# A change to a kernel

A Trainium2 kernel in Tile for eight cores. Each change is traced through the code before it is run; then its result is given, and at the end why.

## The inputs

From the reference program:

~~~python
kernel_name = 'mk_seq_postln_d1_jaxref_r4_a902ff'
_drawn_inputs = setup_float32
def setup_float32(seed: int=0):
    np.random.seed(seed)
    _w = jnp.asarray
    def _L0_attn_setup():
        import jax, jax.numpy as jnp
        import numpy as np
        DIM = 256
        N_HEADS = 16
        HEAD_DIM = DIM // N_HEADS
        SCALE = HEAD_DIM ** (-0.5)
        key = jax.random.key(0)
        k1, k2, k3 = jax.random.split(key, 3)
        x = jax.random.normal(k1, (4, 512, DIM), dtype=jnp.float32)
        w_qkv = jax.random.normal(k2, (DIM, 3 * DIM), dtype=jnp.float32) * DIM ** (-0.5)
        w_proj = jax.random.normal(k3, (DIM, DIM), dtype=jnp.float32) * DIM ** (-0.5)
        b_proj = jnp.zeros((DIM,), dtype=jnp.float32)
        return {'x': x, 'w_qkv': w_qkv, 'w_proj': w_proj, 'b_proj': b_proj}
    _L0_attn_in = _L0_attn_setup()
    def _L0_ffn_setup():
        import jax, jax.numpy as jnp
        import numpy as np
        B, C, D = (2, 512, 256)
        I = 512
        E, K = (8, 2)
        CF = 1.25
        key = jax.random.key(0)
        k1, k2, k3, k4 = jax.random.split(key, 4)
        scale = 0.02
        return {'hidden_states': jax.random.normal(k1, (B, C, D), jnp.float32), 'Wg': jax.random.normal(k2, (E, D), jnp.float32) * scale, 'W1': jax.random.normal(k3, (E, D, 2 * I), jnp.float32) * scale, 'W2': jax.random.normal(k4, (E, I, D), jnp.float32) * scale}
    _L0_ffn_in = _L0_ffn_setup()
    _d = {'L0_attn_x': _L0_attn_in['x'], 'L0_attn_w_qkv': _L0_attn_in['w_qkv'], 'L0_attn_w_proj': _L0_attn_in['w_proj'], 'L0_attn_b_proj': _L0_attn_in['b_proj'], 'L0_ffn_Wg': _L0_ffn_in['Wg'], 'L0_ffn_W1': _L0_ffn_in['W1'], 'L0_ffn_W2': _L0_ffn_in['W2']}
    _x0 = _d['L0_attn_x']
    _d['L0_attn_x'] = jax.random.normal(jax.random.fold_in(jax.random.key(0), 1), (32, 512, 256), dtype=_x0.dtype)
    del _x0
    return _d
def setup_float32(seed=0):
    import zlib
    import numpy as np
    out = dict(_drawn_inputs(seed))
    spreads = {'L0_attn_b_proj': (0.0, 0.1)}
    factors = {'L0_ffn_Wg': 3.652, 'L0_ffn_W1': 3.188, 'L0_ffn_W2': 3.181}
    for name, (base, spread) in spreads.items():
        noise = np.random.default_rng([zlib.crc32(name.encode()), seed]).standard_normal(out[name].shape)
        drawn = base * np.exp(spread * noise) if base else spread * noise
        out[name] = jnp.asarray(drawn.astype(out[name].dtype))
    for name, factor in factors.items():
        out[name] = (out[name] * factor).astype(out[name].dtype)
    return out
def setup_inputs():
    return {k: jnp.asarray(v).astype(jnp.bfloat16) for k, v in setup_float32(0).items()}
~~~

## The kernel

This version passes the check below.

~~~python
from concourse import mybir, bass
from concourse.bass import IndirectOffsetOnAxis
from concourse.ap import dram_disjoint_views
from concourse.libnrt import PhysicalAddress
from concourse.replica_groups import get_dma_mask_from_physical, logical_to_physical_core_id
BF = mybir.dt.bfloat16
F32 = mybir.dt.float32
I32 = mybir.dt.int32
U32 = mybir.dt.uint32
AF = mybir.ActivationFunctionType
ALU = mybir.AluOpType
AX = mybir.AxisListType
ET = mybir.EngineType
EPS = 1e-5
NB = 4
NT = 16
NU = 2
UB = NB // NU
UT = NT // NU
R = 512 * UB
R1 = R + 128
NJ = 2 * UT + 7
CAP = 5120
DEN_LO = 1e-24
DEN_HI = 1e33
JA = 6
HP = 400
SYNC = mybir.DependencyInfo(mybir.DependencyClass.Sync, mybir.DependencyReason.DATA)
NOSYNC = mybir.DependencyInfo(mybir.DependencyClass.NoSync, mybir.DependencyReason.DATA)
WHY = "the value is clamped or a count where it is made"
def input_shard_spec():
    return {"L0_attn_x": (("core_a", "core_b", "hbm"), None, None)}
def kernel(tc, ins, outs):
    nc = tc.nc
    x_d = ins["L0_attn_x"]
    wqkv_d = ins["L0_attn_w_qkv"]
    wp_d = ins["L0_attn_w_proj"]
    bp_d = ins["L0_attn_b_proj"]
    wg_d = ins["L0_ffn_Wg"]
    w1_d = ins["L0_ffn_W1"]
    w2_d = ins["L0_ffn_W2"]
    out = outs[0]
    from contextlib import ExitStack
    st = ExitStack()
    cp = st.enter_context(tc.sbuf_pool(name="const", bufs=1))
    ps = st.enter_context(tc.tile_pool(name="ps", bufs=1, space=bass.MemoryType.PSUM))
    dr = st.enter_context(tc.tile_pool(name="dr", bufs=1, space=bass.MemoryType.DRAM))
    def pm(shape, dt=F32):
        return ps.tile(shape, dt, tag="m", bufs=3, name="m")
    V, G, S, P = nc.vector, nc.gpsimd, nc.scalar, nc.tensor
    def rsqrt(out_, var, n, pool):
        hv = pool.tile([128, n], F32, name="hv", bufs=2)
        V.tensor_scalar(hv[:], var, EPS, None, op0=ALU.add)
        sh = pool.tile([128, n], I32, name="sh", bufs=2)
        V.tensor_scalar(sh[:], hv[:].bitcast(I32), 1, None, op0=ALU.arith_shift_right)
        V.tensor_scalar(hv[:], hv[:], -0.5, None, op0=ALU.mult)
        y = pool.tile([128, n], F32, name="yn", bufs=2)
        V.tensor_scalar(y[:].bitcast(I32), sh[:], -1.0, 1597463007.0, op0=ALU.mult, op1=ALU.add)
        for i in range(3):
            t = pool.tile([128, n], F32, name="tn", bufs=2)
            V.tensor_tensor(t[:], y[:], y[:], op=ALU.mult)
            V.tensor_tensor(t[:], t[:], hv[:], op=ALU.mult)
            V.scalar_tensor_tensor(y[:] if i < 2 else out_, t[:], 1.5, y[:], op0=ALU.add, op1=ALU.mult)
    x_sb = [cp.tile([128, 4, 256], BF, name=f"x_sb{b}") for b in range(NB)]
    def load_x(b):
        nc.sync.dma_start(out=x_sb[b][:], in_=x_d[b].rearrange("(t p) d -> p t d", p=128))
    load_x(0)
    wq_raw = cp.tile([128, 2, 768], BF, name="wq_raw")
    nc.scalar.dma_start(out=wq_raw[:], in_=wqkv_d.rearrange("(c p) f -> p c f", p=128))
    for b in range(1, NB):
        load_x(b)
    wp_pad = cp.tile([128, 4, 264], BF, name="wp_pad")
    G.memset(wp_pad[:], 0.0)
    wp_v = wp_d.rearrange("(m q a p r) d -> p q r m a d", m=2, q=2, a=2, p=2)
    wg_raw = cp.tile([8, 256], BF, name="wg_raw")
    brow = cp.tile([1, 8], BF, name="brow")
    bias = cp.tile([128, 256], BF, name="bias")
    bT = cp.tile([128, 2], BF, name="bT")
    for j in range(4):
        for m in range(2):
            nc.scalar.dma_start(out=wp_pad[32 * j:32 * j + 16, 2 * m:2 * m + 2, 0:256], in_=wp_v[j // 2][j % 2][:, m])
    nc.scalar.dma_start(out=wg_raw[:], in_=wg_d[:, :])
    nc.scalar.dma_start(out=bias[:], in_=bp_d[:].unsqueeze(0).to_broadcast([128, 256]))
    nc.scalar.dma_start(out=bT[:], in_=bp_d.rearrange("(c p) -> p c", p=128))
    ident = cp.tile([128, 128], BF, name="ident")
    G.memset(ident[:], 0.0)
    G.affine_select(out=ident[:], in_=ident[:], compare_op=ALU.not_equal, fill=1.0, base=0,
                    pattern=[[-1, 128]], channel_multiplier=1)
    hrow = cp.tile([128, 4], F32, name="hrow")
    for a in range(4):
        V.tensor_reduce(hrow[:, a:a + 1], ident[:].rearrange("p (j a r) -> p j a r", a=4, r=16)[:, :, a, :],
                        axis=AX.XY, op=ALU.add)
    v_aug = [cp.tile([128, 4, 16, 32], BF, name=f"v_aug{b}") for b in range(2)]
    for b in range(2):
        G.memset(v_aug[b][:], 1.0)
    upper = cp.tile([128, 128], BF, name="upper")
    G.memset(upper[:], 0.0)
    G.affine_select(out=upper[:], in_=upper[:], compare_op=ALU.is_ge, fill=1.0, base=0,
                    pattern=[[-1, 128]], channel_multiplier=1)
    ones = cp.tile([128, 128], BF, name="ones")
    V.memset(ones[:], 1.0)
    it = cp.tile([128, 8], I32, name="it")
    G.iota(it[:], pattern=[[-1, 8]], base=8, channel_multiplier=0)
    w8 = cp.tile([128, 8], F32, name="w8")
    V.tensor_copy(w8[:], it[:])
    er = cp.tile([128, 8], F32, name="er")
    V.tensor_scalar(er[:], w8[:], -float(R1), 8.0 * R1, op0=ALU.mult, op1=ALU.add)
    itj = cp.tile([1, NJ], I32, name="itj")
    G.iota(itj[:], pattern=[[1, NJ]], base=0, channel_multiplier=0)
    jt = cp.tile([1, NJ], F32, name="jt")
    V.tensor_copy(jt[:], itj[:])
    itr = cp.tile([128, 8, 8], I32, name="itr")
    G.iota(itr[:], pattern=[[1, 8], [-1, 8]], base=0, channel_multiplier=0)
    tri = cp.tile([128, 8, 8], F32, name="tri")
    V.tensor_scalar(tri[:], itr[:], 0.0, None, op0=ALU.is_gt)
    reset = cp.tile([128, 8, 4], F32, name="reset")
    V.memset(reset[:], 1.0)
    V.memset(reset[:, :, 0:1], 0.0)
    zero8 = cp.tile([128, 8], F32, name="zero8")
    V.memset(zero8[:], 0.0)
    zero = cp.tile([128, 256], BF, name="zero")
    V.memset(zero[:], 0.0)
    x1 = cp.tile([128, NT, 256], BF, name="x1")
    mv = cp.tile([128, NT, 2], F32, name="mv")
    rstd = cp.tile([128, NT], F32, name="rstd")
    lraw = cp.tile([128, NT, 8], F32, name="lraw")
    den = cp.tile([128, 8, 32], F32, name="den")
    oh = [cp.tile([128, NT, 8], F32, name=f"oh{k}") for k in range(2)]
    pos = cp.tile([128, NT, 8], F32, name="pos")
    gt = [cp.tile([128, NT], F32, name=f"gt{k}") for k in range(2)]
    cnt = [cp.tile([128, 8], F32, name=f"cnt{b}") for b in range(NB)]
    tb = [cp.tile([128, 8], F32, name=f"tb{u}") for u in range(NU)]
    wreg = [cp.tile([1, NJ], I32, name=f"wreg{u}") for u in range(NU)]
    rreg = [cp.tile([1, NJ], I32, name=f"rreg{u}") for u in range(NU)]
    hs = cp.tile([128, JA, 2, 512], BF, name="hs")
    wall = cp.tile([128, 8, 3072], BF, name="wall")
    wallf = wall[:].rearrange("p e f -> p (e f)")
    xs_d = [dr.tile([8 * R1 + 128, 256], BF, name=f"xs_d{u}") for u in range(NU)]
    ys_d = [dr.tile([NJ * 128, 256], BF, name=f"ys_d{u}") for u in range(NU)]
    for u in range(NU):
        nc.sync.dma_start(out=xs_d[u][8 * R1:, :], in_=zero[:])
    yviews = [dram_disjoint_views(ys_d[u], NJ) for u in range(NU)]
    wgT = cp.tile([128, 2, 8], BF, name="wgT")
    swg = cp.tile([128, 8], F32, name="swg")
    def setup_proj():
        for c in range(2):
            t = pm([128, 8], BF)
            P.transpose(t[:], wg_raw[:, 128 * c:128 * c + 128], ident[0:8, 0:8])
            V.tensor_copy(wgT[:, c, :], t[:])
        yield 500
        for g in range(4):
            t = pm([128, 2, 128], BF)
            for c in range(2):
                P.transpose(t[:, c, :], wp_pad[:, g, 128 * c:128 * c + 128], ident[:])
            wpT = ap.tile([128, 2, 128], BF, name="wpT", bufs=2)
            V.tensor_copy(wpT[:], t[:])
            yield 500
            t2 = pm([128, 8])
            for c in range(2):
                P.matmul(t2[:], lhsT=wpT[:, c, :], rhs=wgT[:, c, :], start=c == 0, stop=c == 1)
            V.tensor_copy(wp_pad[:, g, 256:264], t2[:])
        yield 500
        t = pm([1, 8])
        for c in range(2):
            P.matmul(t[:], lhsT=bT[:, c:c + 1], rhs=wgT[:, c, :], start=c == 0, stop=c == 1)
        V.tensor_copy(brow[:], t[:])
        t = pm([128, 8])
        for c in range(2):
            P.matmul(t[:], lhsT=ones[:], rhs=wgT[:, c, :], start=c == 0, stop=c == 1)
        V.tensor_copy(swg[:], t[:])
        yield 200
    chain = []
    def chained(i):
        if len(chain) >= 2:
            tc.add_manual_dep(i.ins, chain[-2].ins.name, SYNC, reason="small transfers stay quick")
        chain.append(i)
    def clear_xs(u, tag):
        er_ = rp.tile([1, 8], I32, name="crow", bufs=1)
        V.tensor_tensor(er_[:], er[0:1, :], cnt[u * UB + UB - 1][0:1, :], op=ALU.add)
        for r in nc.values_load_multi_w_load_instructions(er_[:], engines=[ET.SP], min_val=0, max_val=8 * R1 - 128,
                                                          skip_runtime_bounds_check_because=WHY)[1]:
            i = nc.sync.dma_start(out=xs_d[u][bass.ds(r, 128), :], in_=zero[:])
            key = f"scatter{u}{tag}"
            tc.declare_no_dep(i.ins, group=key, reason="no assignment has a slot there")
            tc.add_to_no_dep_group(key, i.ins)
    def load_expert(e):
        for dst, src in ((wall[:, e, 0:2048].rearrange("p (c f) -> p c f", c=2), w1_d[e].rearrange("(c p) f -> p c f", p=128)),
                         (wall[:, e, 2048:3072].rearrange("p (c d) -> p c d", c=4), w2_d[e].rearrange("(c p) d -> p c d", p=128))):
            chained(G.dma_start(out=dst, in_=src))
    T = {}
    def prep_items(b):
        def xt():
            xT = ap.tile([128, 2, 512], BF, name="xT", bufs=3)
            T["xT", b] = xT
            for c in range(2):
                t = pm([128, 512], BF)
                for k in range(4):
                    P.transpose(t[:, 128 * k:128 * k + 128], x_sb[b][:, k, 128 * c:128 * c + 128], ident[:])
                V.tensor_copy(xT[:, c, :], t[:])
                yield 512
        def v(k):
            xT = T["xT", b]
            t = pm([128, 2, 256])
            for s in range(2):
                for c in range(2):
                    P.matmul(t[:, s, :], lhsT=xT[:, c, 128 * (k + s):128 * (k + s) + 128], rhs=wq_raw[:, c, 512:768],
                             start=c == 0, stop=c == 1)
                    yield 256
            V.tensor_copy(v_aug[b % 2][:, k:k + 2, :, 0:16], t[:].rearrange("p s (h r) -> p s h r", r=16))
        def q(m):
            if m == 0:
                T["q", b] = ap.tile([128, 2, 512], BF, name="q", bufs=2)
            t = pm([128, 512])
            for c in range(2):
                P.matmul(t[:], lhsT=wq_raw[:, c, 128 * m:128 * m + 128], rhs=T["xT", b][:, c, :], start=c == 0, stop=c == 1)
                yield 512
            V.tensor_copy(T["q", b][:, m, :], t[:])
        def k(m):
            if m == 0:
                T["k", b] = ap.tile([128, 8, 512], BF, name="k", bufs=2)
            t = pm([128, 512])
            for c in range(2):
                P.matmul(t[:], lhsT=wq_raw[:, c, 256 + 128 * m:384 + 128 * m], rhs=T["xT", b][:, c, :], start=c == 0, stop=c == 1)
                yield 512
            kf = ap.tile([128, 512], BF, name="kf", bufs=2)
            V.tensor_copy(kf[:], t[:])
            for a in range(4):
                V.tensor_scalar(T["k", b][:, 4 * m + a, :], kf[:], hrow[:, a:a + 1], None, op0=ALU.mult)
        return dict(x=xt(), q0=q(0), k0=k(0), v0=v(0), v2=v(2), q1=q(1), k1=k(1))
    def prep_order(d):
        return [d[k] for k in ("x", "q0", "k0", "v0", "v2", "q1", "k1")]
    queue = []
    late = []
    def pump(cols):
        while queue and cols > 0:
            try:
                cols -= next(queue[0])
            except StopIteration:
                queue.pop(0)
    def drain():
        pump(1 << 30)
    def run(*gens):
        for g in gens:
            for _ in g:
                pass
    def prep_guard(b):
        xT = T["xT", b]
        indcol = ap.tile([128, 1], F32, name="indcol")
        V.tensor_reduce(indcol[:], ident[:].rearrange("p (j r) -> p j r", r=32)[:, :, 16], axis=AX.X, op=ALU.add)
        pads = []
        for i in range(2):
            dst = ap.tile([128, 8, 512], BF, name="k", bufs=2)
            for g in range(4):
                m, a = g // 2, g % 2
                w = ap.tile([128, 2, 4, 32], BF, name="wpad", bufs=1)
                V.memset(w[:], 0.0)
                for c in range(2):
                    for j in range(4):
                        h = 256 * i + 128 * m + 64 * (j % 2) + 32 * a + 16 * (j // 2)
                        V.tensor_copy(w[:, c, j, 0:16], wq_raw[:, c, h:h + 16])
                t = pm([128, 512])
                for c in range(2):
                    P.matmul(t[:], lhsT=w[:, c].rearrange("p j r -> p (j r)"), rhs=xT[:, c, :], start=c == 0, stop=c == 1)
                if i == 0:
                    V.tensor_copy(dst[:, g, :], t[:])
                else:
                    V.tensor_scalar(dst[:, g, :], t[:], indcol[:], None, op0=ALU.add)
            pads.append(dst)
        qT, kT = pads
        for qt in range(4):
            mx = ap.tile([128, 16], F32, name="mx", bufs=1)
            for h in range(16):
                g, j = h // 4, h % 4
                t = pm([128, 512])
                P.matmul(t[:], lhsT=qT[32 * j:32 * j + 32, g, 128 * qt:128 * qt + 128],
                         rhs=kT[32 * j:32 * j + 32, g, :], start=True, stop=True)
                V.tensor_reduce(mx[:, h:h + 1], t[:], axis=AX.X, op=ALU.max)
            mm = ap.tile([128, 16, 32], BF, name="mm", bufs=1)
            V.memset(mm[:], 0.0)
            V.tensor_scalar(mm[:, :, 16], mx[:], -1.0, None, op0=ALU.mult)
            t = pm([128, 4, 128], BF)
            for g in range(4):
                P.transpose(t[:, g, :], mm[:, 4 * g:4 * g + 4, :].rearrange("p j r -> p (j r)"), ident[:])
            V.tensor_tensor(qT[:, 0:4, 128 * qt:128 * qt + 128], qT[:, 0:4, 128 * qt:128 * qt + 128], t[:], op=ALU.add)
        T["q", b], T["k", b] = qT, kT
    def attention(b, plan, guard=False):
        pend = None
        def av_step(g, kc, es):
            if kc == 0:
                T["av"] = ps.tile([128, 512], F32, tag="av", bufs=1, name="av")
            av = T["av"]
            for j in range(4):
                P.matmul(av[32 * j:32 * j + 32, :], lhsT=v_aug[b % 2][:, kc, 8 * (g // 2) + 4 * (j % 2) + 2 * (g % 2) + j // 2, :],
                         rhs=es[j // 2][:, j % 2, :], start=kc == 0, stop=kc == 3)
            if kc == 3:
                a = ap.tile([128, 512], F32, name="avs", bufs=5)
                V.tensor_copy(a[:], av[:])
                if b == NB - 1 and g == 3:
                    normalise_here(b, g, a)
                elif b == NB - 1 and g == 2:
                    normalise(b, g, [a])
                elif g % 2 == 0:
                    T["a"] = a
                else:
                    normalise(b, g - 1, [T["a"], a])
        def normalise(b, g, aa):
            dd = dr.tile([8, 512], F32, name="dd", bufs=3)
            for i, a in enumerate(aa):
                nc.sync.dma_start(out=dd[4 * i:4 * i + 4, :], in_=a[16:128:32, :])
            T["dd"] = dd
            n = 64 * len(aa)
            dn = den[0:n, 2 * b + g // 2, :]
            nc.sync.dma_start(out=dn, in_=dd[0:4 * len(aa), :].rearrange("h (a f) -> (h a) f", f=32))
            def rest(after):
                rec = ap.tile([128, 32], F32, name="rec", bufs=3)
                i = V.reciprocal(rec[0:n, :], dn)
                if after is not None:
                    tc.add_manual_dep(i.ins, after.ins.name, NOSYNC, reason="the transfer takes a while")
                rd = dr.tile([8, 512], F32, name="rd", bufs=3)
                nc.sync.dma_start(out=rd[0:4 * len(aa), :].rearrange("h (a f) -> (h a) f", f=32), in_=rec[0:n, :])
                rb = ap.tile([128, 2, 512], F32, name="rb", bufs=1)
                for j in range(4):
                    nc.sync.dma_start(out=rb[32 * j:32 * j + 32, 0:len(aa), :],
                                      in_=rd[0:4 * len(aa), :].rearrange("(i j) q -> j i q", j=4)[j].unsqueeze(0).to_broadcast([32, len(aa), 512]))
                def scale(after):
                    for i, a in enumerate(aa):
                        oT = ap.tile([128, 512], BF, name="oT", bufs=6)
                        m = V.tensor_tensor(oT[:], a[:], rb[:, i, :], op=ALU.mult)
                        if after is not None:
                            tc.add_manual_dep(m.ins, after.ins.name, NOSYNC, reason="the transfer takes a while")
                        T["oT", b, g + i] = oT
                if guard:
                    scale(None)
                else:
                    late.append([4, scale])
            if guard:
                rest(None)
            else:
                late.append([4 if g == 2 and b < NB - 1 else 3, rest])
        def normalise_here(b, g, a):
            dd = T["dd"]
            nc.sync.dma_start(out=dd[4:8, :], in_=a[16:128:32, :])
            nc.sync.dma_start(out=den[64:128, 2 * b + 1, :], in_=dd[4:8, :].rearrange("h (a f) -> (h a) f", f=32))
            rf = pm([128, 512])
            V.stream_shuffle(rf[:], a[:], [16 + i % 16 for i in range(32)])
            for c in range(4):
                V.reciprocal(rf[:, 128 * c:128 * c + 128], rf[:, 128 * c:128 * c + 128])
            oT = ap.tile([128, 512], BF, name="oT", bufs=6)
            V.tensor_tensor(oT[:], a[:], rf[:], op=ALU.mult)
            T["oT", b, g] = oT
        steps = [(g, kc) for g in range(4) for kc in range(4)]
        def scores(g, kc, pr):
            with tc.high_priority(offset=HP):
                sc = ps.tile([128, 2, 512], F32, tag="sc", bufs=2, name="sc")
                for jj in range(2):
                    if guard:
                        rows, gq, gk = slice(32 * (2 * pr + jj), 32 * (2 * pr + jj) + 32), g, g
                    else:
                        rows, gq, gk = slice(64 * jj, 64 * jj + 64), g // 2, 2 * g + pr
                    qk = P.matmul(sc[:, jj, :], lhsT=T["k", b][rows, gk, 128 * kc:128 * kc + 128],
                             rhs=T["q", b][rows, gq, :], start=True, stop=True)
                e = ap.tile([128, 2, 512], BF, name="e", bufs=6)
                S.activation(e[:], sc[:], AF.Exp, scale=0.25)
            return e, qk
        for s, (g, kc) in enumerate(steps):
            queue.extend(plan.get(s, []))
            e0, _ = scores(g, kc, 0)
            pump(700)
            e1, qk = scores(g, kc, 1)
            for item in late:
                item[0] -= 1
            while late and late[0][0] == 0:
                late.pop(0)[1](qk)
            if pend:
                with tc.high_priority(offset=HP):
                    av_step(*pend)
            pend = (g, kc, [e0, e1])
            pump(400)
            if plan.get("drain") == s:
                drain()
        with tc.high_priority(offset=HP):
            av_step(*pend)
    def tail_items(b):
        def residual():
            xb = ap.tile([128, 4, 256], F32, name="xb", bufs=1)
            G.tensor_tensor(xb[:], x_sb[b][:], bias[:].unsqueeze(1).to_broadcast([128, 4, 256]), op=ALU.add)
            T["xb", b] = xb
            yield 0
        def proj(k):
            n = 4 * b + k
            xT = T["xT", b]
            y = pm([128, 264])
            for g in range(4):
                P.matmul(y[:], lhsT=T["oT", b, g][:, 128 * k:128 * k + 128], rhs=wp_pad[:, g, :], start=g == 0, stop=False)
                yield 264
            P.matmul(y[:, 256:264], lhsT=ones[0:1, :], rhs=brow[:], start=False, stop=False)
            for c in range(2):
                P.matmul(y[:, 256:264], lhsT=xT[:, c, 128 * k:128 * k + 128], rhs=wgT[:, c, :], start=False, stop=c == 1)
            yield 100
            z = ap.tile([128, 256], F32, name="z1", bufs=4)
            T["z1", n] = z
            V.tensor_tensor(z[:], y[:, 0:256], T["xb", b][:, k, :], op=ALU.add)
            V.tensor_copy(lraw[:, n, :], y[:, 256:264])
            bn = ap.tile([128, 6], F32, name="bn", bufs=4)
            V.bn_stats(bn[:], z[:])
            V.bn_aggr(mv[:, n, :], bn[:])
            if k == 3:
                sl = slice(4 * b, 4 * b + 4)
                rsqrt(rstd[:, sl], mv[:, sl, 1], 4, ap)
                for n in range(4 * b, 4 * b + 4):
                    V.tensor_scalar(x1[:, n, :], T["z1", n][:], mv[:, n, 0:1], rstd[:, n:n + 1], op0=ALU.subtract, op1=ALU.mult)
        return [residual()] + [proj(k) for k in range(4)]
    def bc(a, n=4):
        return a.unsqueeze(2).to_broadcast([128, n, 8])
    def bce(a, n=4):
        return a.unsqueeze(1).to_broadcast([128, n, 8])
    def t8(name, n=4):
        return rp.tile([128, n, 8], F32, name=name, bufs=1)
    def tn(name, n=4):
        return rp.tile([128, n], F32, name=name, bufs=1)
    def route(b, tag):
        it = route_(b, tag)
        while True:
            with tc.high_priority(offset=HP):
                try:
                    next(it)
                except StopIteration:
                    return
            yield 1 << 20
    def route_(b, tag):
        u, sl = b // UB, slice(4 * b, 4 * b + 4)
        lg = t8("lg")
        V.tensor_tensor(lg[:], bc(mv[:, sl, 0]), bce(swg[:]), op=ALU.mult)
        V.tensor_tensor(lg[:], lraw[:, sl, :], lg[:], op=ALU.subtract)
        V.tensor_tensor(lg[:], lg[:], bc(rstd[:, sl]), op=ALU.mult)
        top = []
        src = lg
        for k in range(2):
            m = tn(f"m{k}")
            V.tensor_reduce(m[:], src[:], axis=AX.X, op=ALU.max)
            eq = t8(f"eq{k}")
            V.tensor_tensor(eq[:], src[:], bc(m[:]), op=ALU.is_equal)
            V.tensor_tensor(eq[:], eq[:], bce(w8[:]), op=ALU.mult)
            c = tn(f"c{k}")
            V.tensor_reduce(c[:], eq[:], axis=AX.X, op=ALU.max)
            V.tensor_tensor(oh[k][:, sl, :], bce(w8[:]), bc(c[:]), op=ALU.is_equal)
            top.append(m)
            if k == 0:
                l2 = t8("l2")
                V.scalar_tensor_tensor(l2[:], oh[0][:, sl, :], -1e30, lg[:], op0=ALU.mult, op1=ALU.add)
                src = l2
        sel = rp.tile([128, 4, 8], BF, name="sel", bufs=1)
        V.tensor_tensor(sel[:], oh[0][:, sl, :], oh[1][:, sl, :], op=ALU.add)
        yield
        pre = pm([128, 2, 4, 8])
        P.matmul(pre[:, 0].rearrange("p t e -> p (t e)"), lhsT=upper[:], rhs=sel[:].rearrange("p t e -> p (t e)"), start=True, stop=True)
        P.matmul(pre[:, 1].rearrange("p t e -> p (t e)"), lhsT=ones[:], rhs=sel[:].rearrange("p t e -> p (t e)"), start=True, stop=True)
        totc = rp.tile([128, 8, 4], F32, name="totc", bufs=1)
        V.tensor_copy(totc[:], pre[:, 1].rearrange("p t e -> p e t"))
        cum = rp.tile([128, 8, 4], F32, name="cum", bufs=1)
        V.tensor_tensor_scan(cum[:].rearrange("p e t -> p (e t)"), reset[:].rearrange("p e t -> p (e t)"),
                             totc[:].rearrange("p e t -> p (e t)"), 0.0, op0=ALU.mult, op1=ALU.add)
        carry = zero8 if b % UB == 0 else cnt[b - 1]
        ps_ = pos[:, sl, :]
        V.tensor_tensor(ps_, cum[:].rearrange("p e t -> p t e"), totc[:].rearrange("p e t -> p t e"), op=ALU.subtract)
        V.tensor_tensor(ps_, ps_, pre[:, 0], op=ALU.add)
        V.tensor_tensor(ps_, ps_, bce(carry[:]), op=ALU.add)
        V.tensor_tensor(cnt[b][:], carry[:], cum[:, :, 3], op=ALU.add)
        slotf = t8("slotf")
        V.tensor_tensor(slotf[:], ps_, bce(er[:]), op=ALU.add)
        slots = []
        for k in range(2):
            w = t8(f"w{k}")
            V.tensor_tensor(w[:], slotf[:], oh[k][:, sl, :], op=ALU.mult)
            sf = tn(f"sf{k}")
            V.tensor_reduce(sf[:], w[:], axis=AX.X, op=ALU.add)
            si = rp.tile([128, 4], U32, name=f"si{k}", bufs=2)
            V.tensor_copy(si[:], sf[:])
            slots.append(si)
        for n in range(4):
            for k in range(2):
                i = G.indirect_dma_start(out=xs_d[u][:, :], out_offset=IndirectOffsetOnAxis(ap=slots[k][:, n:n + 1], axis=0),
                                         in_=x1[:, 4 * b + n, :], in_offset=None)
                key = f"scatter{u}{tag}"
                tc.declare_no_dep(i.ins, group=key, reason="every assignment has a slot of its own")
                tc.add_to_no_dep_group(key, i.ins)
        d = tn("d")
        V.tensor_tensor(d[:], top[1][:], top[0][:], op=ALU.subtract)
        th = tn("th")
        S.activation(th[:], d[:], AF.Tanh, scale=-0.5)
        V.tensor_scalar(gt[0][:, sl], th[:], 0.5, 0.5, op0=ALU.mult, op1=ALU.add)
        V.tensor_scalar(gt[1][:, sl], th[:], -0.5, 0.5, op0=ALU.mult, op1=ALU.add)
    def table(u, tag=""):
        clear_xs(u, tag)
        c = cnt[u * UB + UB - 1]
        ti = rp.tile([128, 8], I32, name="ti", bufs=1)
        V.tensor_scalar(ti[:], c[:], 127.0, None, op0=ALU.add)
        V.tensor_scalar(ti[:], ti[:], 7, None, op0=ALU.arith_shift_right)
        tf = rp.tile([128, 8], F32, name="tf", bufs=1)
        V.tensor_copy(tf[:], ti[:])
        tcum = rp.tile([128, 8], F32, name="tcum", bufs=1)
        V.tensor_tensor_scan(tcum[:], ones[:, 0:8], tf[:], 0.0, op0=ALU.mult, op1=ALU.add)
        ge = rp.tile([1, NJ, 8], F32, name="ge", bufs=1)
        V.tensor_tensor(ge[:], tcum[0:1, :].unsqueeze(1).to_broadcast([1, NJ, 8]),
                        jt[:].unsqueeze(2).to_broadcast([1, NJ, 8]), op=ALU.is_le)
        ef = rp.tile([1, NJ], F32, name="ef", bufs=1)
        V.tensor_reduce(ef[:], ge[:], axis=AX.X, op=ALU.add)
        V.tensor_scalar(ef[:], ef[:], 7.0, None, op0=ALU.min)
        V.tensor_scalar(wreg[u][:], ef[:], 3072.0, None, op0=ALU.mult)
        V.scalar_tensor_tensor(ef[:], ge[:, :, 7], 1000.0, ef[:], op0=ALU.mult, op1=ALU.add)
        V.tensor_tensor(ge[:], ge[:], tf[0:1, :].unsqueeze(1).to_broadcast([1, NJ, 8]), op=ALU.mult)
        bf = rp.tile([1, NJ], F32, name="bf", bufs=1)
        V.tensor_reduce(bf[:], ge[:], axis=AX.X, op=ALU.add)
        V.tensor_tensor(bf[:], jt[:], bf[:], op=ALU.subtract)
        V.tensor_scalar(bf[:], bf[:], 128.0, None, op0=ALU.mult)
        V.scalar_tensor_tensor(bf[:], ef[:], float(R1), bf[:], op0=ALU.mult, op1=ALU.add)
        V.tensor_scalar(rreg[u][:], bf[:], 8.0 * R1, None, op0=ALU.min)
        V.tensor_tensor(tb[u][:], tcum[:], tf[:], op=ALU.subtract)
        V.tensor_scalar(tb[u][:], tb[u][:], 128.0, None, op0=ALU.mult)
    def regs(t, j0, eng, hi):
        n = min(8, NJ - j0)
        return nc.values_load_multi_w_load_instructions(t[0:1, j0:j0 + n], engines=[eng], min_val=0, max_val=hi,
                                                        skip_runtime_bounds_check_because=WHY)[1]
    def moe_regs(u, what):
        pe, sp = [], []
        for j0 in range(0, NJ, 8):
            pe.extend(regs(wreg[u], j0, ET.PE, 7 * 3072))
            if what == "all":
                sp.extend(regs(rreg[u], j0, ET.SP, 8 * R1))
        return pe, sp
    def moe1a(u, j, rg):
        with tc.high_priority(offset=60):
            xg = rp.tile([128, 256], BF, name="xg", bufs=6)
            nc.sync.dma_start(out=xg[:], in_=xs_d[u][bass.ds(rg[1][j], 128), :])
            t = pm([128, 2, 128], BF)
            for c in range(2):
                P.transpose(t[:, c, :], xg[:, 128 * c:128 * c + 128], ident[:])
            xgT = rp.tile([128, 2, 128], BF, name="xgT", bufs=4)
            V.tensor_copy(xgT[:], t[:])
        T["xgT", u, j] = xgT
    def moe1b(u, j, rg, direct):
        pe, xgT = rg[0], T["xgT", u, j]
        if direct:
            h = ps.tile([128, 2, 512], F32, tag="sc", bufs=2, name="h")
            hh = [h[:, 0, :], h[:, 1, :]]
        else:
            hh = [pm([128, 512])[:] for i in range(2)]
        for i in range(2):
            for c in range(2):
                P.matmul(hh[i], lhsT=xgT[:, c, :], rhs=wallf[:, bass.ds(pe[j] + (c * 1024 + i * 512), 512)],
                         start=c == 0, stop=c == 1)
                yield 512
        if direct:
            gl = rp.tile([128, 512], BF, name="gl", bufs=2)
            S.activation(gl[:], hh[0], AF.Gelu)
            hm = rp.tile([128, 512], BF, name="hm", bufs=3)
            V.tensor_tensor(hm[:], gl[:], hh[1], op=ALU.mult)
            T["hm", u, j] = hm[:]
        else:
            for i in range(2):
                V.tensor_copy(hs[:, j, i, :], hh[i])
            T["hm", u, j] = hs[:, j, 0, :]
    def gelus():
        S.activation(hs[:, :, 0, :], hs[:, :, 0, :], AF.Gelu)
        for j in range(JA):
            V.tensor_tensor(hs[:, j, 0, :], hs[:, j, 0, :], hs[:, j, 1, :], op=ALU.mult)
    def moe2a(u, j):
        t = pm([128, 4, 128], BF)
        for c in range(4):
            P.transpose(t[:, c, :], T["hm", u, j][:, 128 * c:128 * c + 128], ident[:])
        hT = rp.tile([128, 4, 128], BF, name="hT", bufs=3)
        S.copy(hT[:], t[:])
        T["hT", u, j] = hT
    def moe2b(u, j, rg):
        pe, hT = rg[0], T["hT", u, j]
        y = pm([128, 256])
        for c in range(4):
            P.matmul(y[:], lhsT=hT[:, c, :], rhs=wallf[:, bass.ds(pe[j] + (2048 + c * 256), 256)], start=c == 0, stop=c == 3)
        ysb = rp.tile([128, 256], BF, name="ysb", bufs=4)
        S.copy(ysb[:], y[:])
        nc.sync.dma_start(out=yviews[u][j][128 * j:128 * j + 128, :], in_=ysb[:])
    def early(u, rg, n):
        for j in range(n):
            for i in range(3 if j == 0 else 1):
                jj = i if j == 0 else j + 2
                if jj < n:
                    moe1a(u, jj, rg())
                    yield 256
            yield from moe1b(u, j, rg(), False)
    def pipeline(work, rg, at={}):
        full = [w for w in work if not w[2]]
        for u, j, _ in full[:2]:
            moe1a(u, j, rg[u])
        nxt = 2
        for i in range(len(work) + 2):
            for f in at.get(i, []):
                f()
            if i < len(work) and not work[i][2]:
                if nxt < len(full):
                    moe1a(full[nxt][0], full[nxt][1], rg[full[nxt][0]])
                    nxt += 1
                run(moe1b(work[i][0], work[i][1], rg[work[i][0]], True))
            if 1 <= i <= len(work):
                moe2a(*work[i - 1][:2])
            if i >= 2:
                u, j, _ = work[i - 2]
                moe2b(u, j, rg[u])
    for e in range(8):
        load_expert(e)
    rp = st.enter_context(tc.sbuf_pool(name="rp", bufs=1))
    man = st.enter_context(tc.manual_schedule(engines={ET.PE}))
    with tc.sbuf_pool(name="ap", bufs=1) as ap:
        pr = [prep_items(b) for b in range(NB)]
        rt = [route(b, "") for b in range(NB)]
        rgs = {}
        def do(f):
            f()
            yield 0
        def names(b, *keys):
            return [pr[b][k] for k in keys]
        def part(g):
            try:
                yield next(g) and 1
            except StopIteration:
                pass
        def plan(**kw):
            p = {}
            for d in kw.pop("more", []):
                for k, v in d.items():
                    p.setdefault(k, []).extend(v)
            for k, v in kw.items():
                k = int(k[1:]) if k[0] == "w" else k
                if k == "drain":
                    p[k] = v
                else:
                    p[k] = p.get(k, []) + v
            return p
        def rg0():
            rgs[0] = moe_regs(0, "all")
        run(*names(0, "x", "q0", "k0"))
        moe = early(0, lambda: rgs[0], JA)
        def some(g, n):
            for _ in range(n):
                c = next(g, None)
                if c is None:
                    return
                yield c
        def settle(b):
            run(*prep_order(pr[b]))
        attention(0, plan(w0=names(0, "v0", "v2"), drain=0, w1=names(0, "q1", "k1"), w3=[setup_proj()],
                          w6=list(prep_order(pr[1]))))
        settle(1)
        attention(1, plan(w0=list(prep_order(pr[2])), w9=tail_items(0), w14=[part(rt[0])]))
        settle(2)
        attention(2, plan(w0=names(3, "x", "q0"), w2=[part(rt[0])] + names(3, "k0", "v0", "v2", "q1", "k1"), w9=tail_items(1),
                          w13=[part(rt[1])]))
        settle(3)
        attention(3, plan(w0=[part(rt[1]), do(lambda: table(0))], w9=tail_items(2), w11=[do(rg0), moe], w13=[part(rt[2])]))
        run(part(rt[2]))
        while late:
            late.pop(0)[1](None)
        b1 = rp.tile([128, 2], F32, name="b1")
        dall = den[:].rearrange("p a f -> p (a f)")
        V.tensor_reduce(b1[:, 0:1], dall, axis=AX.X, op=ALU.max)
        V.tensor_reduce(b1[:, 1:2], dall, axis=AX.X, op=ALU.min)
        b2 = rp.tile([128, 2], F32, name="b2")
        V.tensor_scalar(b2[:, 0:1], b1[:, 0:1], DEN_HI, None, op0=ALU.is_gt)
        V.tensor_scalar(b2[:, 1:2], b1[:, 1:2], DEN_LO, None, op0=ALU.is_lt)
        bad = rp.tile([128, 1], BF, name="bad")
        V.tensor_tensor(bad[:], b2[:, 0:1], b2[:, 1:2], op=ALU.add)
        drain()
        run(*tail_items(3))
        fp = pm([1, 1])
        P.matmul(fp[:], lhsT=bad[:], rhs=ones[:, 0:1], start=True, stop=True)
        fi = rp.tile([1, 1], I32, name="fi")
        V.tensor_copy(fi[:], fp[:])
        _, (flag,) = nc.values_load_multi_w_load_instructions(fi[:], min_val=0, max_val=1024, skip_runtime_bounds_check_because=WHY)
        with tc.If(flag > 0):
            for b in range(NB):
                d = prep_items(b)
                run(d["x"], d["v0"], d["v2"])
                prep_guard(b)
                attention(b, {}, True)
                run(*tail_items(b))
                if b < NB - 1:
                    run(route(b, "x"))
            table(0, "x")
            rgx = moe_regs(0, "all")
            run(early(0, lambda: rgx, JA))
    mp = st.enter_context(tc.sbuf_pool(name="mp", bufs=1))
    call = mp.tile([128, 8, 8], F32, name="call")
    prev = mp.tile([128, NU, 8], F32, name="prev")
    def exchange():
        ctot = mp.tile([128, 8], F32, name="ctot")
        V.tensor_tensor(ctot[:], cnt[UB - 1][:], cnt[NB - 1][:], op=ALU.add)
        with tc.collective(replica_groups=[list(range(8))], shared_outs=[call[:]], sems=1) as cc:
            (recv,) = cc.sems
            inc = cc.remote_dma_broadcast_einops(call[:], ctot[:], remote_sem=recv, repeat="R p f -> S p R f")
            cc.wait_inc(recv, inc, acquire=[call[:]])
        pid = V.partition_id()
        lower = mp.tile([128, 8, 8], F32, name="lower")
        V.tensor_tensor(lower[:], call[:].rearrange("p r e -> p e r"),
                        tri[:, bass.ds(pid, 1), :].to_broadcast([128, 8, 8]), op=ALU.mult)
        V.tensor_reduce(prev[:, 0, :], lower[:], axis=AX.X, op=ALU.add)
        V.tensor_tensor(prev[:, 1, :], prev[:, 0, :], cnt[UB - 1][:], op=ALU.add)
    gsl = {}
    def gather_slots(u):
        sl = slice(UT * u, UT * u + UT)
        yrow = mp.tile([128, UT, 8], F32, name="yrow", bufs=1)
        V.tensor_tensor(yrow[:], pos[:, sl, :], bce(tb[u][:], UT), op=ALU.add)
        for k in range(2):
            w = mp.tile([128, UT, 8], F32, name="gw", bufs=2)
            V.tensor_tensor(w[:], yrow[:], oh[k][:, sl, :], op=ALU.mult)
            sf = mp.tile([128, UT], F32, name="gsf", bufs=2)
            V.tensor_reduce(sf[:], w[:], axis=AX.X, op=ALU.add)
            si = mp.tile([128, UT], U32, name=f"gs{k}", bufs=2)
            V.tensor_copy(si[:], sf[:])
            gsl[u, k] = si
    def gates(u):
        sl = slice(UT * u, UT * u + UT)
        kp = mp.tile([128, UT, 8], F32, name="kp", bufs=1)
        V.tensor_tensor(kp[:], pos[:, sl, :], bce(prev[:, u, :], UT), op=ALU.add)
        V.tensor_scalar(kp[:], kp[:], float(CAP), None, op0=ALU.is_lt)
        for k in range(2):
            w = mp.tile([128, UT, 8], F32, name="gw", bufs=2)
            V.tensor_tensor(w[:], kp[:], oh[k][:, sl, :], op=ALU.mult)
            sf = mp.tile([128, UT], F32, name="gsf", bufs=2)
            V.tensor_reduce(sf[:], w[:], axis=AX.X, op=ALU.add)
            V.tensor_tensor(gt[k][:, sl], gt[k][:, sl], sf[:], op=ALU.mult)
    fin = mp.tile([128, NT, 256], BF, name="fin")
    def combine(u, n0, w=4):
        zs, mv2 = [], mp.tile([128, w, 2], F32, name="mv2", bufs=2)
        for i in range(w):
            n = UT * u + n0 + i
            r = []
            for k in range(2):
                rk = mp.tile([128, 256], BF, name=f"r{k}", bufs=8)
                G.indirect_dma_start(out=rk[:], out_offset=None, in_=ys_d[u][:, :],
                                     in_offset=IndirectOffsetOnAxis(ap=gsl[u, k][:, n0 + i:n0 + i + 1], axis=0))
                r.append(rk)
            z = mp.tile([128, 256], F32, name="z", bufs=6)
            V.scalar_tensor_tensor(z[:], r[0][:], gt[0][:, n:n + 1], x1[:, n, :], op0=ALU.mult, op1=ALU.add)
            V.scalar_tensor_tensor(z[:], r[1][:], gt[1][:, n:n + 1], z[:], op0=ALU.mult, op1=ALU.add)
            bn = mp.tile([128, 6], F32, name="bn2", bufs=4)
            V.bn_stats(bn[:], z[:])
            V.bn_aggr(mv2[:, i, :], bn[:])
            zs.append(z)
        rr2 = mp.tile([128, w], F32, name="rr2", bufs=2)
        rsqrt(rr2[:], mv2[:, :, 1], w, mp)
        for i in range(w):
            V.tensor_scalar(fin[:, UT * u + n0 + i, :], zs[i][:], mv2[:, i, 0:1], rr2[:, i:i + 1], op0=ALU.subtract, op1=ALU.mult)
    ev = mp.tile([128, 8, NT, 256], BF, name="ev")
    def ship(cc, pieces):
        outv = [out[4 * r:4 * r + 4].rearrange("b (t p) d -> p (b t) d", p=128) for r in range(8)]
        for arm in tc.SwitchCoreId([ET.Pool, ET.SP], n=256):
            r, base = arm.logical % 8, arm.logical - arm.logical % 8
            phys = [logical_to_physical_core_id(base + i, arm.node_id_4) for i in range(8)]
            to = PhysicalAddress.from_phys(phys[0], node_id=arm.node_id_4)
            masks = [0] + [get_dma_mask_from_physical(phys[i], phys[0]) for i in range(1, 8)]
            assert phys[r] == arm.pa.phys
            if r == 0:
                cc.wait_entry_barrier(synchronizes=[ev[:]])
            for t, w, sem in pieces:
                if r:
                    cc.remote_dma(ev[:, r, t:t + w, :].rearrange("p t d -> p (t d)"),
                                  fin[:, t:t + w, :].rearrange("p t d -> p (t d)"), remote_sem=sem,
                                  pid=to.pnc, routing_id=to.rid, dma_engine_mask=masks[r])
                else:
                    nc.sync.dma_start(out=outv[0][:, t:t + w, :], in_=fin[:, t:t + w, :])
                    cc.wait_inc(sem, sum(bin(m).count("1") for m in masks), acquire=[ev[:, :, t:t + w, :]])
                    for i in range(1, 8):
                        nc.sync.dma_start(out=outv[i][:, t:t + w, :], in_=ev[:, i, t:t + w, :])
    rg = {0: moe_regs(0, "all")}
    gelus()
    def rg1():
        rg[1] = moe_regs(1, "all")
    work = [(0, j, False) for j in range(JA, NJ)] + [(0, j, True) for j in range(JA)] + [(1, j, False) for j in range(NJ)]
    at = {0: [lambda: run(part(rt[3]))], 4: [lambda: run(part(rt[3])), lambda: table(1)],
          9: [exchange, lambda: gather_slots(0), lambda: gates(0), lambda: gather_slots(1), lambda: gates(1)], NJ - JA - 4: [rg1]}
    for i in range(2):
        at[NJ + 4 + 6 * i] = [lambda i=i: combine(0, 4 * i)]
    pipeline(work, rg, at)
    with tc.collective(replica_groups=[list(range(8))], shared_outs=[ev[:]], sems=6) as cc:
        ship(cc, [(0, 4, cc.sems[0]), (4, 4, cc.sems[1])])
        combine(1, 0)
        combine(1, 4)
        ship(cc, [(8 + 2 * i, 2, cc.sems[2 + i]) for i in range(4)])
    st.close()
~~~

## The check

Each version is built for the chip and then run in the instruction-level simulator with its race detector on. The run must end, and the outputs must be finite and agree with the reference within bounds. A version can fail by a data race, a semaphore race, a deadlock, NaN or inf, wrong values, a read of memory that it has not written, or a refusal by the build. The simulator fills memory that was never written with NaN and refuses most reads of bytes that still belong to an earlier tile. Tile gives a tile its slot at its first write; tiles of one tag take their slots in the order in which the code first writes them, while other ready work may be reordered; a deadlock over slots is found when the kernel is built.

## Change 1, to the kernel above

~~~diff
--- before.py
+++ after.py
@@ -187,10 +187,12 @@
         for dst, src in ((wall[:, e, 0:2048].rearrange("p (c f) -> p c f", c=2), w1_d[e].rearrange("(c p) f -> p c f", p=128)),
                          (wall[:, e, 2048:3072].rearrange("p (c d) -> p c d", c=4), w2_d[e].rearrange("(c p) d -> p c d", p=128))):
             chained(G.dma_start(out=dst, in_=src))
-    T = {}
+    T = {"guard": False}
+    def few(n, g):
+        return g if T["guard"] else n
     def prep_items(b):
         def xt():
-            xT = ap.tile([128, 2, 512], BF, name="xT", bufs=3)
+            xT = ap.tile([128, 2, 512], BF, name="xT", bufs=few(3, 1))
             T["xT", b] = xT
             for c in range(2):
                 t = pm([128, 512], BF)
@@ -222,7 +224,7 @@
             for c in range(2):
                 P.matmul(t[:], lhsT=wq_raw[:, c, 256 + 128 * m:384 + 128 * m], rhs=T["xT", b][:, c, :], start=c == 0, stop=c == 1)
                 yield 512
-            kf = ap.tile([128, 512], BF, name="kf", bufs=2)
+            kf = ap.tile([128, 512], BF, name="kf", bufs=few(2, 1))
             V.tensor_copy(kf[:], t[:])
             for a in range(4):
                 V.tensor_scalar(T["k", b][:, 4 * m + a, :], kf[:], hrow[:, a:a + 1], None, op0=ALU.mult)
@@ -293,7 +295,7 @@
                 P.matmul(av[32 * j:32 * j + 32, :], lhsT=v_aug[b % 2][:, kc, 8 * (g // 2) + 4 * (j % 2) + 2 * (g % 2) + j // 2, :],
                          rhs=es[j // 2][:, j % 2, :], start=kc == 0, stop=kc == 3)
             if kc == 3:
-                a = ap.tile([128, 512], F32, name="avs", bufs=5)
+                a = ap.tile([128, 512], F32, name="avs", bufs=few(5, 3))
                 V.tensor_copy(a[:], av[:])
                 if b == NB - 1 and g == 3:
                     normalise_here(b, g, a)
@@ -312,7 +314,7 @@
             dn = den[0:n, 2 * b + g // 2, :]
             nc.sync.dma_start(out=dn, in_=dd[0:4 * len(aa), :].rearrange("h (a f) -> (h a) f", f=32))
             def rest(after):
-                rec = ap.tile([128, 32], F32, name="rec", bufs=3)
+                rec = ap.tile([128, 32], F32, name="rec", bufs=few(3, 1))
                 i = V.reciprocal(rec[0:n, :], dn)
                 if after is not None:
                     tc.add_manual_dep(i.ins, after.ins.name, NOSYNC, reason="the transfer takes a while")
@@ -324,7 +326,7 @@
                                       in_=rd[0:4 * len(aa), :].rearrange("(i j) q -> j i q", j=4)[j].unsqueeze(0).to_broadcast([32, len(aa), 512]))
                 def scale(after):
                     for i, a in enumerate(aa):
-                        oT = ap.tile([128, 512], BF, name="oT", bufs=6)
+                        oT = ap.tile([128, 512], BF, name="oT", bufs=few(6, 4))
                         m = V.tensor_tensor(oT[:], a[:], rb[:, i, :], op=ALU.mult)
                         if after is not None:
                             tc.add_manual_dep(m.ins, after.ins.name, NOSYNC, reason="the transfer takes a while")
@@ -345,7 +347,7 @@
             V.stream_shuffle(rf[:], a[:], [16 + i % 16 for i in range(32)])
             for c in range(4):
                 V.reciprocal(rf[:, 128 * c:128 * c + 128], rf[:, 128 * c:128 * c + 128])
-            oT = ap.tile([128, 512], BF, name="oT", bufs=6)
+            oT = ap.tile([128, 512], BF, name="oT", bufs=few(6, 4))
             V.tensor_tensor(oT[:], a[:], rf[:], op=ALU.mult)
             T["oT", b, g] = oT
         steps = [(g, kc) for g in range(4) for kc in range(4)]
@@ -359,7 +361,7 @@
                         rows, gq, gk = slice(64 * jj, 64 * jj + 64), g // 2, 2 * g + pr
                     qk = P.matmul(sc[:, jj, :], lhsT=T["k", b][rows, gk, 128 * kc:128 * kc + 128],
                              rhs=T["q", b][rows, gq, :], start=True, stop=True)
-                e = ap.tile([128, 2, 512], BF, name="e", bufs=6)
+                e = ap.tile([128, 2, 512], BF, name="e", bufs=few(6, 4))
                 S.activation(e[:], sc[:], AF.Exp, scale=0.25)
             return e, qk
         for s, (g, kc) in enumerate(steps):
@@ -666,44 +668,31 @@
         b2 = rp.tile([128, 2], F32, name="b2")
         V.tensor_scalar(b2[:, 0:1], b1[:, 0:1], DEN_HI, None, op0=ALU.is_gt)
         V.tensor_scalar(b2[:, 1:2], b1[:, 1:2], DEN_LO, None, op0=ALU.is_lt)
-        bad = rp.tile([128, 1], BF, name="bad")
+        bad = cp.tile([128, 1], BF, name="bad")
         V.tensor_tensor(bad[:], b2[:, 0:1], b2[:, 1:2], op=ALU.add)
         drain()
         run(*tail_items(3))
-        fp = pm([1, 1])
-        P.matmul(fp[:], lhsT=bad[:], rhs=ones[:, 0:1], start=True, stop=True)
-        fi = rp.tile([1, 1], I32, name="fi")
-        V.tensor_copy(fi[:], fp[:])
-        _, (flag,) = nc.values_load_multi_w_load_instructions(fi[:], min_val=0, max_val=1024, skip_runtime_bounds_check_because=WHY)
-        with tc.If(flag > 0):
-            for b in range(NB):
-                d = prep_items(b)
-                run(d["x"], d["v0"], d["v2"])
-                prep_guard(b)
-                attention(b, {}, True)
-                run(*tail_items(b))
-                if b < NB - 1:
-                    run(route(b, "x"))
-            table(0, "x")
-            rgx = moe_regs(0, "all")
-            run(early(0, lambda: rgx, JA))
     mp = st.enter_context(tc.sbuf_pool(name="mp", bufs=1))
-    call = mp.tile([128, 8, 8], F32, name="call")
+    call = mp.tile([128, 8, 9], F32, name="call")
+    ctot = mp.tile([128, 9], F32, name="ctot")
     prev = mp.tile([128, NU, 8], F32, name="prev")
+    def any_bad():
+        fp = pm([128, 1])
+        P.matmul(fp[:], lhsT=ones[:], rhs=bad[:], start=True, stop=True)
+        V.tensor_copy(ctot[:, 8:9], fp[:])
     def exchange():
-        ctot = mp.tile([128, 8], F32, name="ctot")
-        V.tensor_tensor(ctot[:], cnt[UB - 1][:], cnt[NB - 1][:], op=ALU.add)
+        V.tensor_tensor(ctot[:, 0:8], cnt[UB - 1][:], cnt[NB - 1][:], op=ALU.add)
         with tc.collective(replica_groups=[list(range(8))], shared_outs=[call[:]], sems=1) as cc:
             (recv,) = cc.sems
             inc = cc.remote_dma_broadcast_einops(call[:], ctot[:], remote_sem=recv, repeat="R p f -> S p R f")
             cc.wait_inc(recv, inc, acquire=[call[:]])
         pid = V.partition_id()
         lower = mp.tile([128, 8, 8], F32, name="lower")
-        V.tensor_tensor(lower[:], call[:].rearrange("p r e -> p e r"),
+        V.tensor_tensor(lower[:], call[:, :, 0:8].rearrange("p r e -> p e r"),
                         tri[:, bass.ds(pid, 1), :].to_broadcast([128, 8, 8]), op=ALU.mult)
         V.tensor_reduce(prev[:, 0, :], lower[:], axis=AX.X, op=ALU.add)
         V.tensor_tensor(prev[:, 1, :], prev[:, 0, :], cnt[UB - 1][:], op=ALU.add)
-    gsl = {}
+    gsl = {(u, k): mp.tile([128, UT], U32, name=f"gs{u}{k}") for u in range(NU) for k in range(2)}
     def gather_slots(u):
         sl = slice(UT * u, UT * u + UT)
         yrow = mp.tile([128, UT, 8], F32, name="yrow", bufs=1)
@@ -713,9 +702,7 @@
             V.tensor_tensor(w[:], yrow[:], oh[k][:, sl, :], op=ALU.mult)
             sf = mp.tile([128, UT], F32, name="gsf", bufs=2)
             V.tensor_reduce(sf[:], w[:], axis=AX.X, op=ALU.add)
-            si = mp.tile([128, UT], U32, name=f"gs{k}", bufs=2)
-            V.tensor_copy(si[:], sf[:])
-            gsl[u, k] = si
+            V.tensor_copy(gsl[u, k][:], sf[:])
     def gates(u):
         sl = slice(UT * u, UT * u + UT)
         kp = mp.tile([128, UT, 8], F32, name="kp", bufs=1)
@@ -749,7 +736,6 @@
         rsqrt(rr2[:], mv2[:, :, 1], w, mp)
         for i in range(w):
             V.tensor_scalar(fin[:, UT * u + n0 + i, :], zs[i][:], mv2[:, i, 0:1], rr2[:, i:i + 1], op0=ALU.subtract, op1=ALU.mult)
-    ev = mp.tile([128, 8, NT, 256], BF, name="ev")
     def ship(cc, pieces):
         outv = [out[4 * r:4 * r + 4].rearrange("b (t p) d -> p (b t) d", p=128) for r in range(8)]
         for arm in tc.SwitchCoreId([ET.Pool, ET.SP], n=256):
@@ -775,11 +761,38 @@
     def rg1():
         rg[1] = moe_regs(1, "all")
     work = [(0, j, False) for j in range(JA, NJ)] + [(0, j, True) for j in range(JA)] + [(1, j, False) for j in range(NJ)]
-    at = {0: [lambda: run(part(rt[3]))], 4: [lambda: run(part(rt[3])), lambda: table(1)],
+    at = {0: [lambda: run(part(rt[3]))], 4: [lambda: run(part(rt[3])), lambda: table(1), any_bad],
           9: [exchange, lambda: gather_slots(0), lambda: gates(0), lambda: gather_slots(1), lambda: gates(1)], NJ - JA - 4: [rg1]}
     for i in range(2):
         at[NJ + 4 + 6 * i] = [lambda i=i: combine(0, 4 * i)]
     pipeline(work, rg, at)
+    gf = mp.tile([1, 1], F32, name="gf")
+    V.tensor_reduce(gf[:], call[0:1, :, 8], axis=AX.X, op=ALU.add)
+    fi = mp.tile([1, 1], I32, name="fi")
+    V.tensor_copy(fi[:], gf[:])
+    _, (flag,) = nc.values_load_multi_w_load_instructions(fi[:], min_val=0, max_val=1024, skip_runtime_bounds_check_because=WHY)
+    with tc.If(flag > 0):
+        T["guard"] = True
+        with tc.sbuf_pool(name="apx", bufs=1) as ap:
+            for b in range(NB):
+                d = prep_items(b)
+                run(d["x"], d["v0"], d["v2"])
+                prep_guard(b)
+                attention(b, {}, True)
+                run(*tail_items(b))
+                run(route(b, "x"))
+        table(0, "x")
+        table(1, "x")
+        rgx = {u: moe_regs(u, "all") for u in range(NU)}
+        pipeline([(u, j, False) for u in range(NU) for j in range(NJ)], rgx)
+        exchange()
+        for u in range(NU):
+            gather_slots(u)
+            gates(u)
+        for n in range(0, UT, 4):
+            combine(0, n)
+    ep = st.enter_context(tc.sbuf_pool(name="ep", bufs=1))
+    ev = ep.tile([128, 8, NT, 256], BF, name="ev")
     with tc.collective(replica_groups=[list(range(8))], shared_outs=[ev[:]], sems=6) as cc:
         ship(cc, [(0, 4, cc.sems[0]), (4, 4, cc.sems[1])])
         combine(1, 0)
~~~

### Trace

1. Hunks in order.
 - `T = {"guard": False}` and `few(n, g)`; the tags xT, kf, avs, rec, oT and e take smaller `bufs` when the flag is set.
 - `bad` moves from `rp` to `cp`. The early `fp`/`fi`/`tc.If` block is removed.
 - `call` becomes [128,8,9], and `ctot` is hoisted as [128,9]. `any_bad` writes column 8; `exchange` writes columns 0:8 and reads `call[:, :, 0:8]`.
 - `gsl` becomes four persistent tiles.
 - `ev` moves from `mp` to a new pool `ep`.
 - After `pipeline`, `gf`/`fi`/flag and a new If rerun attention, routing, both MoE units, a second `exchange`, slots, gates and `combine(0, ·)`.

2. Does `any_bad` have legal operands? `P.matmul(fp[:], lhsT=ones[:], rhs=bad[:])` has K=128, M=128, N=1, both inputs bf16 in SBUF, output fp32 in one PSUM bank of tag m, with start and stop set. VectorE copies it to `ctot[:, 8:9]` in SBUF. `bad` is written by V before `drain()`, and work index 4 comes long after. Column 8 is therefore written at index 4 and columns 0:8 at index 9, before the broadcast reads all nine.

3. Is the flag equal on every core? Each core broadcasts its count of bad partitions, replicated on 128 rows; row 0 of `call` holds eight counts in column 8. `V.tensor_reduce(gf[:], call[0:1, :, 8], ...)` sums [1,8] into [1,1] fp32, at most 1024, which is `max_val`. All cores therefore branch alike, so a collective inside the If is entered by all or by none.

4. Who writes `call` before `gf` reads it? `cc.wait_inc(recv, inc, acquire=[call[:]])` at index 9 precedes it, and the acquire names all of `call`. The rearrangement "R p f -> S p R f" matches destination [128,8,9] and source [128,9] on f=9. Rows are 36 bytes, aligned for fp32.

5. The removed block: did its If order something still needed? It followed `tail_items(3)` and preceded `rg = {0: moe_regs(0, "all")}` and `gelus()`. `hs` is written by `early` copies drained before `gelus`, a tracked dependence. `mp` reuses bytes of the closed `ap`; Tile releases follow all accessors. The last PE users of `ap` are the `proj(3)` matmuls, which stand before the pipeline in the manual PE order. A first write into `mp` thus waits only on earlier instructions, and no cycle forms.

6. Space. Is there room for `apx` while `mp` is open? In bytes per partition, `cp`: wall 49152, hs 12288, x_sb 8192, v_aug 8192, x1 8192, wq_raw 3072, wp_pad 2112, and the rest about 7400, giving about 98600. `rp`: xg 3072, xgT 2048, gl 2048, hm 3072, hT 3072, ysb 2048, small tiles about 2700, giving about 18100. `mp` without ev: fin 8192, r0/r1 8192, z 6144, small tiles about 2450, giving about 25000. The base is about 141700.
 - `apx`: k 16384, e 4×2048=8192, avs 3×2048=6144, rb 4096, oT 4096, xb 4096, z1 4096, xT 2048, mm 1024, wpad 512, small tiles about 1000, giving about 51700. The sum is 193400, against about 212,800.
 - `ep`: 65536 on the base gives about 207200, leaving about 5700. `apx` is closed before `ep` opens. The old peak also had `ev` beside `mp`; growth is only about a hundred bytes (`call` 256 to 288, `ctot` 32 to 64, `gf`).

7. Do the smaller `bufs` deadlock? The flag is set before the first tile of `apx`. e: `pend` holds two, the current step makes two, so 4 suffices. avs: with guard, `rest(None)` and `scale(None)` run inside `normalise`, so two are live at once. For b=3, one goes at g=2 and one at g=3. oT: g=0..3 for one b are all read by `tail_items(b)` before b+1 writes. xT: one per b, last read in `proj(3)` of that b. rec and rb: written and consumed within each pair. Trips b=0, 1 and 3 all fit.

8. Do closures see the new pool? `with tc.sbuf_pool(name="apx", bufs=1) as ap` rebinds the same function variable `ap`, so `prep_items`, `prep_guard` and `attention` use it. `queue` and `late` are empty then. `T["dd"]` is set at g=2 before `normalise_here` uses it.

9. Do values survive the If whichever way it goes? `gsl`, `prev`, `fin`, `gt`, `tb`, `cnt` and `pos` are all allocated outside. `gates` multiplies `gt` in place, but `route(b,"x")` rewrites it first for all four b. On the skipped branch the first-pass values of all of these remain, and `combine(0,0)` and `combine(0,4)` at indices 27 and 33 have filled fin[0:8].

10. DRAM reuse inside the If: `xs_d[u]` is scattered again under group `scatter{u}x`. Only members of one group skip ordering, so earlier reads stay ordered. `yviews[u][j]` is rewritten after the gathers of `combine(0, ·)`, through the same view-to-base tracking that orders the gather after the first writes.

11. Registers: `rgx` holds 23 values for each u, so 46 on PE and 46 on SP together. Formerly `rg1` at index 13 overlapped only the remaining part of unit 0. The number of registers per engine is not printed, and the Trainium skill does not say it; this stays a risk of refusal.

12. The second collective in the If reuses `call` and `ctot`. Earlier reads of `call` (`lower`, `gf`) precede it on V, and `shared_outs=[call[:]]` announces the buffer anew. How the builder accounts for remote semaphores in a branch is not printed. In a run whose denominators lie within 1e-24..1e33 the branch is skipped by all cores, so only its build matters.

13. `ev` in `ep`: its bytes may have been `apx` tiles. The collective naming `shared_outs=[ev[:]]` and `cc.wait_entry_barrier(synchronizes=[ev[:]])` come after the If, so peers send only after that entry.

14. Weighing: no certain fault was found. What remains is build refusal, from 46 registers per engine or from a collective in a branch, both resting on unseen rules. The riskiest new access is the read of `call[0:1, :, 8]`, closed by the `wait_inc` with acquire on `call`. A pass is expected.

Verdict before the run: it passes the check (chance of passing: 66 in 100).

### Result

The version passed the check.

## Why change 1 passed

A near version read memory that it had not written, or went out of bounds:

~~~text
concourse.bass_interp.WorkerFailure: Worker process crashed during simulation: 1 (exit code 1), 2 (exit code 1), 3 (exit code 1), 4 (exit code 1), 5 (exit code 1), 6 (exit code 1), 7 (exit code 1), 8 (exit code 1)
Worker 1 raised RuntimeError: Attempt to read data for sbuf tensor gs0_9283 (id: 1458) accessed memory that's potentially conflicting with
- gs0_2914 (line 705, id: 488)
(The other workers' errors are in this exception's `raised`, and on stderr.)
~~~

From that version to this one:

~~~diff
--- before.py
+++ after.py
@@ -693,5 +693,5 @@
         V.tensor_reduce(prev[:, 0, :], lower[:], axis=AX.X, op=ALU.add)
         V.tensor_tensor(prev[:, 1, :], prev[:, 0, :], cnt[UB - 1][:], op=ALU.add)
-    gsl = {}
+    gsl = {(u, k): mp.tile([128, UT], U32, name=f"gs{u}{k}") for u in range(NU) for k in range(2)}
     def gather_slots(u):
         sl = slice(UT * u, UT * u + UT)
@@ -703,7 +703,5 @@
             sf = mp.tile([128, UT], F32, name="gsf", bufs=2)
             V.tensor_reduce(sf[:], w[:], axis=AX.X, op=ALU.add)
-            si = mp.tile([128, UT], U32, name=f"gs{k}", bufs=2)
-            V.tensor_copy(si[:], sf[:])
-            gsl[u, k] = si
+            V.tensor_copy(gsl[u, k][:], sf[:])
     def gates(u):
         sl = slice(UT * u, UT * u + UT)
~~~

The riskiest place is a tile made inside `with tc.If(flag > 0)` and read after the join. The branch calls `gather_slots(u)` for both units, and after it `combine(1, 0)` and `combine(1, 4)` read `gsl[1, k]`, whichever way the branch went.

In the near version each call ran `si = mp.tile([128, UT], U32, name=f"gs{k}", bufs=2)` and `gsl[u, k] = si`. Python traces the branch body always, so after it the dictionary named the branch's tiles. Those took the two slots of tag `gs0` after the pipeline's two tiles. When the branch is skipped at run time, their writes never execute. The read of `gs0_9283` then meets bytes that still belong to `gs0_2914`: a later and an earlier tile of the tag, the earlier one from line 705, `si = mp.tile(...)`. The message does not name the unit; by the code it is unit 1, since only `gsl[1, k]` is read after the branch.

Here `gsl` is four tiles made once outside the branch, and `V.tensor_copy(gsl[u, k][:], sf[:])` rewrites them in place. Skipped, they hold the pipeline's slots; taken, they hold new ones. The rule, from the code and the message, is that a name read after a branch must mean the same written tile on both paths. The kernel before the change ran its branch before any `gather_slots`, so each `gsl[u, k]` was bound once.

The message implies that the branch was skipped, since a taken branch would have written `gs0_9283`; the taken path was not run.

On a chip. No chip run of this version is shown, and a pass in the simulator leaves that open.

The trace in hindsight. Step 9 decided it: `gsl`, `prev`, `fin`, `gt`, `tb`, `cnt` and `pos` are allocated outside the branch and keep the first pass's values when it is skipped. It lists `gsl` but does not single it out as the one whose allocation the change had to alter; the final step names `call[0:1, :, 8]` as riskiest instead.

Recounting found one false bound. Step 3 takes column 8 for a count of bad partitions, at most 1024 in all. But `bad` adds two comparisons, so a partition with one denominator above `DEN_HI` and another below `DEN_LO` counts 2, and the sum can reach 2048, above `max_val=1024`; nothing in the run shown reaches that. Step 12's "only its build matters" is too broad for a skipped branch: the near version was built and skipped its branch, yet failed at a read after it. The other figures hold: 23 jobs, indices 13, 27 and 33, 46 loaded values on PE and on SP, about 5700 bytes left beside `ev`.

Steps 11 and 12 rested on builder limits that are not printed. The pass settles that these 46 loaded values per engine and a collective inside the branch are accepted by the build; it does not show that the branch body computes correctly.

To carry over. When a runtime branch moves after code whose helpers it calls again, list every Python name that the branch rebinds to a new tile and that later code reads. Each must mean, where it is read, the same written tile on both paths, as here a tile made outside the branch and rewritten in place.
